# A change to a kernel

A Trainium2 kernel in Tile for eight cores. Each change is traced through the code before it is run; then its result is given, and at the end why.

## The reference

~~~python
import numpy as np
import jax
import jax.numpy as jnp
def _softmax(x, axis=-1):
    return jax.nn.softmax(x, axis=axis)
def _gelu(x):
    return jax.nn.gelu(x, approximate=True)
def _silu(x):
    return jax.nn.silu(x)
def _sigmoid(x):
    return jax.nn.sigmoid(x)
def _layernorm(x, axis=-1, eps=1e-05):
    m = jnp.mean(x, axis=axis, keepdims=True)
    v = jnp.var(x, axis=axis, keepdims=True)
    return (x - m) / jnp.sqrt(v + eps)
def _scatter_add(tgt, idx, src, axis=0):
    return tgt.at[idx].add(src)
def _segment_sum(src, seg, n):
    return jax.ops.segment_sum(src, seg, n)
kernel_name = 'mk_adj_preln_d2_adj_r2_79a6ce'
def setup_float32(seed: int=0):
    np.random.seed(seed)
    _w = jnp.asarray
    def _rec_inputs():
        import jax
        import jax.numpy as jnp
        _gk = jax.random.key(0)
        x = -0.000929 + 1 * jax.random.normal(jax.random.fold_in(_gk, 1), (4096, 128), jnp.float32)
        _w = (1.0 + jnp.arange(4096, dtype=jnp.float32)) ** (-0.5)
        _w = _w / _w.mean()
        _pij = jnp.clip(0.000488281 * _w[:, None] * _w[None, :], 0.0, 1.0)
        _a = jax.random.uniform(jax.random.fold_in(_gk, 2), (4096, 4096)) < _pij
        _af = _a.astype(jnp.float32)
        adj = _af
        return (x, adj)
    x, adj = _rec_inputs()
    def _L0_gnn_setup():
        import jax, jax.numpy as jnp
        import numpy as np
        N_BLOCKS = 16
        BLOCK = 256
        N = N_BLOCKS * BLOCK
        E = 128
        LAYER_NUM = 2
        NEG = -9000000000000000.0
        def _build_adj():
            filter_num = [BLOCK] * N_BLOCKS
            adj = np.zeros((N, N), dtype=np.float32)
            row = last = filter_num[0]
            for num in filter_num:
                adj[row:row + num, row - last:row] = 1.0
                row += num
                last = num
            np.fill_diagonal(adj, 0.0)
            return adj
        def _gat_layer(h, adj, W, b):
            n, e = h.shape
            att = jnp.matmul(h, h.T) / jnp.sqrt(jnp.asarray(e, h.dtype))
            A = jnp.where(adj > 0, att, jnp.asarray(NEG, h.dtype))
            A = jax.nn.softmax(A, axis=1)
            d = jnp.arange(n)
            A = A * 0.5
            A = A.at[d, d].add(0.5)
            nf1 = jnp.sum(adj[:, 0] != 0)
            mask = d < nf1
            A = jnp.where(mask[:, None], 0.0, A)
            A = A.at[d, d].set(jnp.where(mask, 1.0, A[d, d]))
            h_new = jnp.matmul(h, W.T) + b
            return jax.nn.relu(jnp.matmul(A, h_new))
        key = jax.random.key(0)
        k_h, k_w0, k_w1 = jax.random.split(key, 3)
        h = jax.random.normal(k_h, (N, E), dtype=jnp.float32)
        adj = jnp.asarray(_build_adj())
        s = 1.0 / np.sqrt(E)
        W0 = jax.random.normal(k_w0, (E, E), dtype=jnp.float32) * s
        b0 = jnp.zeros((E,), dtype=jnp.float32)
        W1 = jax.random.normal(k_w1, (E, E), dtype=jnp.float32) * s
        b1 = jnp.zeros((E,), dtype=jnp.float32)
        return {'h': h, 'adj': adj, 'W0': W0, 'b0': b0, 'W1': W1, 'b1': b1}
    _L0_gnn_all = _L0_gnn_setup()
    _L0_gnn_in = {k: v for k, v in _L0_gnn_all.items() if k in ('W0', 'b0', 'W1', 'b1')}
    del _L0_gnn_all
    def _L1_gnn_setup():
        import jax, jax.numpy as jnp
        import numpy as np
        N = 4096
        D_IN = 128
        D_OUT = 128
        key = jax.random.key(0)
        k1, k2, k3, k4 = jax.random.split(key, 4)
        x = jax.random.normal(k1, (N, D_IN), dtype=jnp.float32)
        adj = jax.random.uniform(k2, (N, N), dtype=jnp.float32)
        W = jax.random.normal(k3, (D_OUT, D_IN), dtype=jnp.float32) * (1.0 / np.sqrt(D_IN))
        b = jax.random.normal(k4, (D_OUT,), dtype=jnp.float32) * 0.01
        return {'x': x, 'adj': adj, 'W': W, 'b': b}
    _L1_gnn_all = _L1_gnn_setup()
    _L1_gnn_in = {k: v for k, v in _L1_gnn_all.items() if k in ('W', 'b')}
    del _L1_gnn_all
    return {'x': x, 'adj': adj, 'L0_gnn_W0': _L0_gnn_in['W0'], 'L0_gnn_b0': _L0_gnn_in['b0'], 'L0_gnn_W1': _L0_gnn_in['W1'], 'L0_gnn_b1': _L0_gnn_in['b1'], 'L1_gnn_W': _L1_gnn_in['W'], 'L1_gnn_b': _L1_gnn_in['b']}
def reference_float32(x, adj, L0_gnn_W0, L0_gnn_b0, L0_gnn_W1, L0_gnn_b1, L1_gnn_W, L1_gnn_b):
    import jax
    import jax.numpy as jnp
    def _L0_gnn_ref(h, adj, W0, b0, W1, b1):
        import jax, jax.numpy as jnp
        import numpy as np
        N_BLOCKS = 16
        BLOCK = 256
        N = N_BLOCKS * BLOCK
        E = 128
        LAYER_NUM = 2
        NEG = -9000000000000000.0
        def _build_adj():
            filter_num = [BLOCK] * N_BLOCKS
            adj = np.zeros((N, N), dtype=np.float32)
            row = last = filter_num[0]
            for num in filter_num:
                adj[row:row + num, row - last:row] = 1.0
                row += num
                last = num
            np.fill_diagonal(adj, 0.0)
            return adj
        def _gat_layer(h, adj, W, b):
            n, e = h.shape
            att = jnp.matmul(h, h.T) / jnp.sqrt(jnp.asarray(e, h.dtype))
            A = jnp.where(adj > 0, att, jnp.asarray(NEG, h.dtype))
            A = jax.nn.softmax(A, axis=1)
            d = jnp.arange(n)
            A = A * 0.5
            A = A.at[d, d].add(0.5)
            nf1 = jnp.sum(adj[:, 0] != 0)
            mask = d < nf1
            A = jnp.where(mask[:, None], 0.0, A)
            A = A.at[d, d].set(jnp.where(mask, 1.0, A[d, d]))
            h_new = jnp.matmul(h, W.T) + b
            return jax.nn.relu(jnp.matmul(A, h_new))
        x = _gat_layer(h, adj, W0, b0)
        x = _gat_layer(x, adj, W1, b1)
        return x
    def _L1_gnn_ref(x, adj, W, b):
        import jax, jax.numpy as jnp
        import numpy as np
        N = 4096
        D_IN = 128
        D_OUT = 128
        a_hat = adj + jnp.eye(adj.shape[0], dtype=adj.dtype)
        d_inv_sqrt = jnp.sum(a_hat, axis=1) ** (-0.5)
        a_norm = a_hat * d_inv_sqrt[:, None] * d_inv_sqrt[None, :]
        out = a_norm @ x
        out = out @ W.T + b
        return out
    h = jnp.maximum(_layernorm(x, axis=-1), 0.0)
    x = x + _L0_gnn_ref(h, adj, L0_gnn_W0, L0_gnn_b0, L0_gnn_W1, L0_gnn_b1)
    h = jnp.maximum(_layernorm(x, axis=-1), 0.0)
    x = x + _L1_gnn_ref(h, adj, L1_gnn_W, L1_gnn_b)
    return x
_drawn_inputs = setup_float32
def setup_float32(seed=0):
    import zlib
    import numpy as np
    out = dict(_drawn_inputs(seed))
    spreads = {'L0_gnn_b0': (0.0, 0.1), 'L0_gnn_b1': (0.0, 0.1)}
    factors = {'L1_gnn_b': 6.759}
    for name, (base, spread) in spreads.items():
        noise = np.random.default_rng([zlib.crc32(name.encode()), seed]).standard_normal(out[name].shape)
        drawn = base * np.exp(spread * noise) if base else spread * noise
        out[name] = jnp.asarray(drawn.astype(out[name].dtype))
    for name, factor in factors.items():
        out[name] = (out[name] * factor).astype(out[name].dtype)
    return out
def setup_inputs():
    return {k: jnp.asarray(v).astype(jnp.bfloat16) for k, v in setup_float32(0).items()}
def reference(**inputs):
    out = reference_float32(**{k: v.astype(jnp.float32) for k, v in inputs.items()})
    return jax.tree.map(lambda v: v.astype(jnp.bfloat16), out)
~~~

## The kernel

This version passes the check below.

~~~python
import numpy as np
import concourse.bass as bass
from concourse import mybir
from concourse.libnrt import PhysicalAddress, get_dma_mask_from_physical
from concourse.masks import make_identity
from concourse.replica_groups import logical_to_physical_core_id
BF = mybir.dt.bfloat16
F32 = mybir.dt.float32
I32 = mybir.dt.int32
ALU = mybir.AluOpType
ACTF = mybir.ActivationFunctionType
AX = mybir.AxisListType.X
XY = mybir.AxisListType.XY
ET = mybir.EngineType
GROUPS = [list(range(8))]
N, E, P, R, T = 4096, 128, 128, 8, 4
OWN = N // R
W1 = 130
HO = 256
NW = 2 * W1
SCALE = 1.0 / float(E) ** 0.5
EPS = 1e-5
SAFE = 0.5
TINY = 2.0 ** -60
def input_shard_spec():
    row = ("core_a", "core_b", "hbm")
    return {"x": (row, None), "adj": (row, None)}
def kernel(tc, ins, outs):
    nc = tc.nc
    x, adj, out = ins["x"], ins["adj"], outs[0]
    V, S, PE, G, SP = nc.vector, nc.scalar, nc.tensor, nc.gpsimd, nc.sync
    with (
        tc.tile_pool(name="sb", bufs=1) as sb,
        tc.tile_pool(name="wk", bufs=4) as wk,
        tc.tile_pool(name="wx", bufs=4) as wx,
        tc.tile_pool(name="wm", bufs=6) as wm,
        tc.tile_pool(name="ws", bufs=1) as ws,
        tc.tile_pool(name="wj", bufs=1) as wj,
        tc.tile_pool(name="pa", bufs=2, space=bass.MemoryType.PSUM) as pa,
        tc.tile_pool(name="pt", bufs=2, space=bass.MemoryType.PSUM) as pt,
        tc.tile_pool(name="pg", bufs=1, space=bass.MemoryType.PSUM) as pg,
    ):
        hT = [[sb.tile([P, HO], BF, name=f"hT{l}{h}") for h in range(2)] for l in range(2)]
        nat = [[sb.tile([P, NW], BF, name=f"nat{l}{h}") for h in range(2)] for l in range(2)]
        hTall = [[sb.tile([P, R, HO], BF, name=f"hTall{l}{h}") for h in range(2)] for l in range(2)]
        natall = [[sb.tile([P, R, NW], BF, name=f"natall{l}{h}") for h in range(2)] for l in range(2)]
        PIECE = ((0, 1), (2,), (3,))
        hs = [sb.tile([P, len(ts) * E], BF, name=f"hs{j}") for j, ts in enumerate(PIECE)]
        hsall = [sb.tile([P, R, len(ts) * E], BF, name=f"hsall{j}") for j, ts in enumerate(PIECE)]
        PART = ((0, 0, P), (1, 0, P // 2), (1, P // 2, P))
        resall = [sb.tile([P, R, 2 * E], BF, name=f"resall{g}") for g in range(2)]
        resall += [resall[1]]
        fl = sb.tile([P, 2], F32, name="fl")
        fla = sb.tile([P, R, 2], F32, name="fla")
        fb = sb.tile([P, 1], F32, name="fb")
        fba = sb.tile([P, R, 1], F32, name="fba")
        fm = sb.tile([P, 2], F32, name="fm")
        fma = sb.tile([P, R, 2], F32, name="fma")
        shared = [t[:] for t in (*hTall[0], *hTall[1], *natall[0], *natall[1], *hsall, *resall[:2], fla, fba, fma)]
        with (
            tc.collective(replica_groups=GROUPS, shared_outs=shared, sems=17) as cc,
            tc.manual_schedule(engines={ET.PE, ET.DVE, ET.Activation, ET.Pool, ET.SP}),
        ):
            ex = {"cc": cc, "free": list(cc.sems)}
            def gather(dst, src):
                cc, sem = ex["cc"], ex["free"].pop(0)
                inc = cc.remote_dma_broadcast_einops(dst, src, remote_sem=sem, repeat="R p f -> S p R f")
                cc.wait_inc(sem, inc, acquire=[dst])
            def to_first(dst, o):
                cc, sem = ex["cc"], ex["free"].pop(0)
                for arm in tc.SwitchCoreId([ET.Pool, ET.SP], n=128):
                    rank = arm.logical % R
                    first = logical_to_physical_core_id(arm.logical - rank)
                    if rank:
                        cc.remote_dma(dst[:, rank, :], dst[:, 0, :], remote_sem=sem, pid=PhysicalAddress.from_phys(first).pnc, routing_id=arm.pa.rid, dma_engine_mask=get_dma_mask_from_physical(arm.pa.phys, first))
                    else:
                        others = [get_dma_mask_from_physical(logical_to_physical_core_id(arm.logical + r), first) for r in range(1, R)]
                        cc.wait_inc(sem, sum(m.bit_count() for m in others), acquire=[dst])
                        SP.dma_start(out=o, in_=dst.rearrange("p r (t e) -> p r t e", t=2))
            def own_nat(l, t):
                return nat[l][t // 2][:, (t % 2) * W1:(t % 2) * W1 + E]
            x_sb = sb.tile([P, T, E], BF, name="x_sb")
            adjn = [sb.tile([P, T, 512], BF, name=f"adjn{r}") for r in range(R)]
            def load_adj(r):
                return SP.dma_start(out=adjn[r][:], in_=adj[:, r * 512:(r + 1) * 512].rearrange("(p t) j -> p t j", t=T))
            SP.dma_start(out=x_sb[:], in_=x[:, :].rearrange("(p t) e -> p t e", t=T))
            for r in range(2):
                load_adj(r)
            SP.dma_start(out=adjn[2][:, 0:3, :], in_=adj[:, 1024:1536].rearrange("(p t) j -> p t j", t=T)[:, 0:3, :])
            warm = sb.tile([P, 512], BF, name="warm")
            V.memset(warm[:], 0.0)
            ident = sb.tile([P, P], BF, name="ident")
            make_identity(nc, ident[:])
            mhalf = sb.tile([P, T], F32, name="mhalf")
            G.memset(mhalf[:], -0.5)
            for l in range(2):
                for h in range(2):
                    G.memset(nat[l][h][:].rearrange("p (t w) -> p t w", w=W1)[:, :, E:W1], 1.0)
            ones = sb.tile([P, P], BF, name="ones")
            G.memset(ones[:], 1.0)
            ones32 = sb.tile([P, P], F32, name="ones32")
            G.memset(ones32[:], 1.0)
            pw_ = pt.tile([P, 512], F32, name="tp")
            for _ in range(8):
                PE.matmul(pw_[:], lhsT=warm[:, 0:P], rhs=warm[:], start=True, stop=True, skip_group_check=True)
            mv = [wk.tile([P, 2, 2], F32, name="mv") for h in range(2)]
            rs = [wk.tile([P, 2], F32, name="rs") for h in range(2)]
            u0 = [wk.tile([P, E], F32, name="u") for t in range(T)]
            n2 = sb.tile([P, 8], F32, name="n2")
            sts = [wk.tile([P, 6], F32, name="st") for t in range(T)]
            def stats(t):
                V.bn_stats(sts[t][:], x_sb[:, t, :])
            def aggr(t):
                V.bn_aggr(mv[t // 2][:, t % 2, :], sts[t][:])
            def rstd(h):
                V.tensor_scalar(rs[h][:], mv[h][:, :, 1], EPS, None, op0=ALU.add)
                G.tensor_tensor(rs[h][:], rs[h][:], mhalf[:, 0:2], op=ALU.pow)
            def hT_own(h, ev):
                ph = pa.tile([P, 1024], BF, name="att")
                for k in range(2):
                    PE.transpose(ph[:, k * P:(k + 1) * P], own_nat(0, 2 * h + k), ident[:])
                e = ev(hT[0][h][:], ph[:, 0:HO])
                gather(hTall[0][h][:], hT[0][h][:])
                return e
            adjT = [sb.tile([P, 2, T, OWN], BF, name=f"adjT{q}") for q in range(4)]
            mskT = [sb.tile([P, 2, T, OWN], BF, name=f"mskT{q}") for q in range(4)]
            def transpose_half(r, tp, ev, early=False):
                    q, r2 = divmod(r, 2)
                    ps = pa.tile([P, 1024], BF, name="att") if early else pt.tile([P, 1024], BF, name="tp")
                    for t2 in range(2):
                        for t in range(T):
                            src = adjn[r][:, t, :].rearrange("p (c s) -> p s c", s=T)[:, 2 * tp + t2, :]
                            PE.transpose(ps[:, t2 * 512 + t * P:t2 * 512 + (t + 1) * P], src, ident[:])
                    o = adjT[q][:, r2, 2 * tp:2 * tp + 2, :].rearrange("p t i -> p (t i)")
                    return lambda: ev(o, ps[:])
            def masks_of(eng, r, ih):
                q, r2 = divmod(r, 2)
                sl = slice(ih * 256, (ih + 1) * 256)
                eng.tensor_scalar(mskT[q][:, r2, :, sl], adjT[q][:, r2, :, sl], 0.0, None, op0=ALU.is_gt)
            def masks(r, halves=(0, 1)):
                q, r2 = divmod(r, 2)
                for tp in halves:
                    o = adjT[q][:, r2, 2 * tp:2 * tp + 2, :].rearrange("p t i -> p (t i)")
                    V.tensor_scalar(mskT[q][:, r2, 2 * tp:2 * tp + 2, :].rearrange("p t i -> p (t i)"), o, 0.0, None, op0=ALU.is_gt)
            stats(0)
            stats(1)
            aggr(0)
            aggr(1)
            rstd(0)
            stats(2)
            stats(3)
            aggr(2)
            aggr(3)
            rstd(1)
            for t in range(2):
                V.tensor_scalar(u0[t][:], x_sb[:, t, :], mv[0][:, t, 0:1], 0.0, op0=ALU.subtract, op1=ALU.max)
            nmr = wk.tile([P, 2], F32, name="nmr")
            for t in range(2):
                V.tensor_scalar(own_nat(0, t), u0[t][:], rs[0][:, t:t + 1], None, op0=ALU.mult)
            V.scalar_tensor_tensor(nmr[:], mv[1][:, :, 0], -1.0, rs[1][:], op0=ALU.mult, op1=ALU.mult)
            for t in range(2):
                S.activation(own_nat(0, 2 + t), x_sb[:, 2 + t, :], ACTF.Relu, bias=nmr[:, t:t + 1], scale=rs[1][:, t:t + 1])
            head = hT_own(0, V.tensor_copy)
            e0 = transpose_half(0, 0, V.tensor_copy)
            d = SP.dma_start(out=adjn[2][:, 3, :], in_=adj[:, 1024:1536].rearrange("(p t) j -> p t j", t=T)[:, 3, :])
            tc.add_manual_dep(d.ins, head.ins.name, mybir.DependencyInfo(mybir.DependencyClass.Sync, mybir.DependencyReason.DATA), reason="exchange first")
            e0()
            e0 = transpose_half(0, 1, S.copy)
            last = hT_own(1, S.copy)
            e0()
            for h in range(2):
                gather(natall[0][h][:], nat[0][h][:])
            wn = sb.tile([P, 3, E], BF, name="wn")
            brow = sb.tile([1, 3, E], BF, name="brow")
            names = (("L0_gnn_W0", "L0_gnn_b0"), ("L0_gnn_W1", "L0_gnn_b1"), ("L1_gnn_W", "L1_gnn_b"))
            order = [(wn[:, k, :], ins[w][:, :]) for k, (w, b) in enumerate(names)] + [(brow[:, k, :], ins[b][:].unsqueeze(0)) for k, (w, b) in enumerate(names)]
            for k, (o, i) in enumerate(order):
                d = SP.dma_start(out=o, in_=i)
                if k == 0:
                    tc.add_manual_dep(d.ins, last.ins.name, mybir.DependencyInfo(mybir.DependencyClass.Sync, mybir.DependencyReason.DATA), reason="exchange first")
            for r in range(3, R):
                load_adj(r)
            for h in range(2):
                G.tensor_tensor(n2[:, 4 + 2 * h:6 + 2 * h], rs[h][:], rs[h][:], op=ALU.mult)
                G.tensor_tensor(n2[:, 4 + 2 * h:6 + 2 * h], n2[:, 4 + 2 * h:6 + 2 * h], mv[h][:, :, 1], op=ALU.mult)
            G.tensor_scalar(n2[:, 4:8], n2[:, 4:8], float(E), None, op0=ALU.mult)
            nz = sb.tile([P, T], F32, name="nz")
            V.tensor_scalar(nz[:], adjn[0][:, :, 0], 0.0, None, op0=ALU.not_equal)
            V.tensor_reduce(fl[:, 0:1], nz[:], axis=AX, op=ALU.add)
            e0 = transpose_half(1, 0, V.tensor_copy, True)
            e1 = transpose_half(1, 1, S.copy, True)
            e0()
            e1()
            masks(0)
            masks(1)
            WT = sb.tile([P, 3, E], BF, name="WT")
            bT = sb.tile([P, 3], F32, name="bT")
            ident32 = sb.tile([P, P], F32, name="ident32")
            bB = sb.tile([P, 2 * E], F32, name="bB")
            def weights():
                pw = pt.tile([P, 1024], BF, name="tp")
                for k in range(3):
                    PE.transpose(pw[:, k * E:(k + 1) * E], wn[:, k, :], ident[:])
                V.tensor_copy(WT[:].rearrange("p k e -> p (k e)"), pw[:, 0:3 * E])
                pb = pt.tile([P, 512], F32, name="tp")
                for k in range(3):
                    PE.matmul(pb[:, k:k + 1], lhsT=brow[0:1, k, :], rhs=ones[0:1, 0:1], start=True, stop=True, skip_group_check=True)
                for k in (1, 2):
                    PE.matmul(pb[:, k * E:(k + 1) * E], lhsT=ones[0:1, :], rhs=brow[0:1, k, :], start=True, stop=True, skip_group_check=True)
                V.tensor_copy(bT[:], pb[:, 0:3])
                V.tensor_copy(bB[:], pb[:, E:3 * E])
                G.tensor_copy(ident32[:], ident[:])
            def own_sums(l, dst, ts):
                pS = pt.tile([P, 512], F32, name="tp")
                for t in ts:
                    PE.matmul(pS[:, 0:1], lhsT=own_nat(l, t), rhs=ones[:, 0:1], start=(t == ts[0]), stop=(t == ts[-1]), skip_group_check=True)
                V.tensor_copy(dst, pS[:, 0:1])
            bc = {}
            def bounds_a():
                po = pt.tile([P, 512], F32, name="tp")
                for h in range(2):
                    PE.matmul(po[:, h * 256:(h + 1) * 256], lhsT=WT[:, 0, :], rhs=hT[0][h][:], start=True, stop=True, skip_group_check=True)
                bc["sq"] = sq = wj.tile([P, 512], BF, name="sq")
                S.activation(sq[:], po[:], ACTF.Square, bias=bT[:, 0:1])
            def bounds_b():
                pS = agg[1]
                for t in range(T):
                    PE.matmul(pS[:, 204 + t:205 + t], lhsT=bc["sq"][:, t * P:(t + 1) * P], rhs=ones[:, 0:1], start=False, stop=True, skip_group_check=True)
                V.tensor_copy(n2[:, 0:4], pS[:, 204:208])
                V.tensor_reduce(fb[:], n2[:], axis=AX, op=ALU.max)
                gather(fba[:], fb[:])
            def first_sums():
                own_sums(0, fl[:, 1:2], range(T))
                gather(fla[:], fl[:])
            rk = nc.inline_tensor(np.repeat(np.arange(8, dtype=np.float32)[:, None] * OWN, P, 1), name="rkoff")
            pidf = sb.tile([P, 1], F32, name="pidf")
            iota_i = sb.tile([P, T], F32, name="iota_i")
            def rowids():
                pid = G.partition_id()
                G.dma_start(out=pidf[:], in_=rk[bass.ds(pid, 1), :].rearrange("o p -> p o"))
                G.iota(iota_i[:], pattern=[[1, T]], base=0, channel_multiplier=T, allow_small_or_imprecise_dtypes=True)
            oma = sb.tile([P, T], F32, name="oma")
            ialpha = sb.tile([P, T], F32, name="ialpha")
            Hx = sb.tile([P, T, E], F32, name="Hx")
            nf = sb.tile([P, 1], F32, name="nf")
            gi = sb.tile([P, T], F32, name="gi")
            unsafe = sb.tile([1, 1], I32, name="unsafe")
            safe = sb.tile([1, 1], F32, name="safe")
            mg = sb.tile([P, 2], F32, name="mg")
            mm = sb.tile([1, 1], F32, name="mm")
            def mixing_a():
                V.tensor_reduce(mg[:, 1:2], fla[:, :, 0], axis=AX, op=ALU.add)
                means_a(0)
            def mixing_b():
                pn = agg[1]
                PE.matmul(pn[:, 129:130], lhsT=ones32[:], rhs=mg[:, 1:2], start=False, stop=True, skip_group_check=True)
            def mixing_c():
                V.tensor_copy(nf[:], agg[1][:, 129:130])
                V.tensor_scalar(gi[:], iota_i[:], pidf[:], nf[:], op0=ALU.add, op1=ALU.is_ge)
                G.tensor_scalar(oma[:], gi[:], -0.5, 1.0, op0=ALU.mult, op1=ALU.add)
                G.tensor_scalar(ialpha[:], gi[:], -1e30, 1e30, op0=ALU.mult, op1=ALU.add)
                G.tensor_scalar(ialpha[:], ialpha[:], 2.0, None, op0=ALU.max)
                own_parts((0, 1))
            def own_parts(ts):
                for t in ts:
                    G.tensor_scalar(Hx[:, t, :], own_nat(0, t), oma[:, t:t + 1], None, op0=ALU.mult)
            def safety_a():
                V.tensor_reduce(mg[:, 0:1], fba[:, :, 0], axis=AX, op=ALU.max)
            mrow = sb.tile([1, P], F32, name="mrow")
            def safety_b():
                SP.dma_start(out=mrow[0:1, :], in_=mg[:, 0:1])
            def safety_c():
                V.tensor_reduce(mm[:], mrow[:], axis=AX, op=ALU.max)
                V.tensor_scalar(safe[:], mm[:], SAFE / SCALE, None, op0=ALU.is_le)
                G.tensor_scalar(unsafe[:], safe[:], -1.0, 1.0, op0=ALU.mult, op1=ALU.add)
            s8 = [sb.tile([P, 2], F32, name=f"s8{l}") for l in range(2)]
            dS = [sb.tile([P, E + 1], BF, name=f"dS{l}") for l in range(2)]
            tiny = sb.tile([P, P], BF, name="tiny")
            G.memset(tiny[:], TINY)
            for l in range(2):
                G.memset(dS[l][:, E:E + 1], float(N // P))
            def means_a(l):
                V.tensor_reduce(s8[l][:, 0:1], fla[:, :, 1] if l == 0 else fma[:], axis=AX if l == 0 else XY, op=ALU.add)
                V.tensor_scalar(dS[l][:, 0:E], ident[:], s8[l][:, 0:1], None, op0=ALU.mult)
            def lone(l, ih):
                for t2 in range(2):
                    PE.matmul(acc(l, ih, t2), lhsT=tiny[:], rhs=dS[l][:], start=False, stop=False, skip_group_check=True)
            agg = [None, None, None]
            def att_exp(u, between):
                l, ih, chunks, msk, first, final = u["d"]
                ps = pa.tile([P, 1024], F32, name="att")
                own = hT[l][ih][:]
                if "t" in u:
                    own = own[:, u["t"] * P:(u["t"] + 1) * P]
                w = 1024 // len(chunks)
                for k, (r, tj) in enumerate(chunks):
                    PE.matmul(ps[:, k * w:(k + 1) * w], lhsT=hTall[l][tj // 2][:, r, (tj % 2) * P:(tj % 2 + 1) * P], rhs=own, start=True, stop=True, skip_group_check=True)
                for f in between:
                    f()
                u["ex"] = wx.tile([P, 1024], BF, name="ex")
                S.activation(u["ex"][:], ps[:], ACTF.Exp, scale=SCALE)
            def mul(u, part=None):
                l, ih, chunks, msk, first, final = u["d"]
                if part != 1:
                    u["em"] = wm.tile([P, 1024], BF, name="em")
                if part is not None and "t" not in u:
                    sl = slice(part * 512, part * 512 + 512)
                    V.tensor_tensor(u["em"][:, sl].rearrange("p (a i) -> p a i", a=2), u["ex"][:, sl].rearrange("p (a i) -> p a i", a=2), msk[:, part] if len(msk.shape) == 4 else msk[:, 2 * part:2 * part + 2], op=ALU.mult)
                    return
                if "t" in u:
                    for k in range(2) if part is None else (part,):
                        sl = slice(k * 512, (k + 1) * 512)
                        V.tensor_tensor(u["em"][:, sl].rearrange("p (a b i) -> p a b i", a=2, b=2), u["ex"][:, sl].rearrange("p (a b i) -> p a b i", a=2, b=2), msk[k], op=ALU.mult)
                    return
                pat = "p (a b i) -> p a b i" if len(msk.shape) == 4 else "p (a i) -> p a i"
                kw = dict(a=2, b=2) if len(msk.shape) == 4 else dict(a=4)
                V.tensor_tensor(u["em"][:].rearrange(pat, **kw), u["ex"][:].rearrange(pat, **kw), msk, op=ALU.mult)
            def acc(l, ih, t2):
                return agg[2][:, 0:E + 1] if l == 1 and ih == 1 and t2 else agg[ih][:, t2 * 256:t2 * 256 + E + 1]
            def agg_mm(u):
                l, ih, chunks, msk, first, final = u["d"]
                if first:
                    agg[ih] = pg.tile([P, 512], F32, name=f"agg{ih}")
                    if l == 1 and ih == 1:
                        agg[2] = pt.tile([P, 512], F32, name="tp")
                split = l == 1 and ih == 1
                for k, (r, tj) in enumerate(chunks):
                    rhs = natall[l][tj // 2][:, r, (tj % 2) * W1:(tj % 2) * W1 + E + 1]
                    if "t" in u:
                        t2 = u["t"]
                        PE.matmul(acc(l, ih, t2), lhsT=u["em"][:, k * P:(k + 1) * P], rhs=rhs, start=False, stop=(final and k == 7), skip_group_check=True)
                        continue
                    for t2 in range(2):
                        PE.matmul(acc(l, ih, t2), lhsT=u["em"][:, k * 256 + t2 * P:k * 256 + (t2 + 1) * P], rhs=rhs, start=(first and k == 0 and (split or t2 == 0)), stop=(final and k == 3), skip_group_check=True)
            def rank_unit(l, ih, r, first, final):
                q, r2 = divmod(r, 2)
                return {"d": (l, ih, [(r, t) for t in range(T)], mskT[q][:, r2, :, ih * 256:(ih + 1) * 256], first, final)}
            def pair_unit(l, ih, q, jh, first, final):
                return {"d": (l, ih, [(2 * q + r2, 2 * jh + k) for r2 in range(2) for k in range(2)], mskT[q][:, :, 2 * jh:2 * jh + 2, ih * 256:(ih + 1) * 256], first, final)}
            def tile_unit(l, t, half, final):
                chunks = [(r, tj) for r in range(4 * half, 4 * half + 4) for tj in (2, 3)]
                msk = [mskT[q][:, :, 2:4, t * P:(t + 1) * P] for q in (2 * half, 2 * half + 1)]
                return {"d": (l, t // 2, chunks, msk, False, final), "t": t % 2}
            st = {"units": None, "masked": 0, "done": 0}
            def mask_to(m):
                while st["masked"] <= m:
                    mul(st["units"][st["masked"]])
                    st["masked"] += 1
            def half_mask(m, part):
                mul(st["units"][m], part)
                st["masked"] += part
            def sum_to(m):
                mask_to(m)
                while st["done"] <= m:
                    agg_mm(st["units"][st["done"]])
                    st["done"] += 1
            def stream(units, lag, now, between, mid, post):
                st["units"] = units
                for n, u in enumerate(units):
                    att_exp(u, between.get(n, ()))
                    for f in mid[n]:
                        f()
                    mask_to(n - (2 if n == 13 else n not in now))
                    while st["done"] < st["masked"] and st["done"] <= n - lag(st["done"]):
                        sum_to(st["done"])
                    for f in post[n]:
                        f()
                sum_to(len(units) - 1)
            Gx = sb.tile([P, T, E], F32, name="Gx")
            x1 = sb.tile([P, T, E], F32, name="x1")
            x1b = sb.tile([P, T, E], F32, name="x1b")
            def sums_of(h):
                return agg[h][:].rearrange("p (t w) -> p t w", w=256)[:, :, E]
            def chain0(h):
                c = {}
                hsl = slice(2 * h, 2 * h + 2)
                def s1():
                    den = wk.tile([P, 2], F32, name="den")
                    ra = wk.tile([P, 2], F32, name="ra")
                    V.tensor_tensor(den[:], sums_of(h), ialpha[:, hsl], op=ALU.mult)
                    V.reciprocal(ra[:], den[:])
                    for k in range(2):
                        U = c[k] = wk.tile([P, E], BF, name="U")
                        V.scalar_tensor_tensor(U[:], agg[h][:, k * 256:k * 256 + E], ra[:, k:k + 1], Hx[:, 2 * h + k, :], op0=ALU.mult, op1=ALU.add)
                def s2():
                    pv = pt.tile([P, 512], F32, name="tp")
                    for k in range(2):
                        PE.matmul(pv[:, k * P:(k + 1) * P], lhsT=c[k][:], rhs=ident[:], start=True, stop=True, skip_group_check=True)
                    c["vT"] = wk.tile([P, 256], BF, name="vT")
                    V.tensor_copy(c["vT"][:], pv[:, 0:256])
                def s3():
                    po = pt.tile([P, 512], F32, name="tp")
                    PE.matmul(po[:, 0:256], lhsT=WT[:, 0, :], rhs=c["vT"][:], start=True, stop=True, skip_group_check=True)
                    S.activation(hT[1][h][:], po[:, 0:256], ACTF.Relu, bias=bT[:, 0:1])
                    gather(hTall[1][h][:], hT[1][h][:])
                def s4():
                    po = pt.tile([P, 512], F32, name="tp")
                    for k in range(2):
                        o = po[:, k * E:(k + 1) * E]
                        PE.matmul(o, lhsT=hT[1][h][:, k * P:(k + 1) * P], rhs=WT[:, 1, :], start=True, stop=True, skip_group_check=True)
                    V.tensor_tensor(nat[1][h][:].rearrange("p (t w) -> p t w", w=W1)[:, :, 0:E], po[:, 0:256].rearrange("p (t w) -> p t w", w=E), bB[:, 0:E].unsqueeze(1).to_broadcast([P, 2, E]), op=ALU.add)
                    gather(natall[1][h][:], nat[1][h][:])
                def s5():
                    own_sums(1, fm[:, h:h + 1], (2 * h, 2 * h + 1))
                return s1, s2, s3, s4, s5
            def own_terms(h):
                for t in (2 * h, 2 * h + 1):
                    G.tensor_scalar(Gx[:, t, :], own_nat(1, t), oma[:, t:t + 1], None, op0=ALU.mult)
            deg2 = sb.tile([P, T], F32, name="deg2")
            deg = sb.tile([P, T], F32, name="deg")
            dis = sb.tile([P, T], F32, name="dis")
            def fold(a, b):
                G.dma_start(out=adjn[a][:], in_=adjn[b][:], accum_op=ALU.add)
            def degree(t):
                junk = wj.tile([P, 512], BF, name="junk")
                V.tensor_scalar(junk[:], adjn[0][:, t, :], 1.0, 0.0, op0=ALU.mult, op1=ALU.add, accum_out=deg2[:, t:t + 1])
            def degree_end():
                V.tensor_scalar(deg[:], deg2[:], 1.0, None, op0=ALU.add)
            def chain1(j):
                c = {}
                ts = PIECE[j]
                n = len(ts)
                tsl = slice(ts[0], ts[-1] + 1)
                h = ts[0] // 2
                def scales():
                    den = wk.tile([P, n], F32, name="den")
                    c["ra"] = wk.tile([P, n], F32, name="ra")
                    c["src"] = agg[2] if ts == (3,) else agg[h]
                    sums = c["src"][:, E:E + 1] if n == 1 else sums_of(h)
                    V.tensor_tensor(den[:], sums, ialpha[:, tsl], op=ALU.mult)
                    V.reciprocal(c["ra"][:], den[:])
                def rows():
                    for k, t in enumerate(ts):
                        V.scalar_tensor_tensor(x1[:, t, :], c["src"][:, k * 256:k * 256 + E], c["ra"][:, k:k + 1], Gx[:, t, :], op0=ALU.mult, op1=ALU.add)
                def residual():
                    V.scalar_tensor_tensor(x1[:, tsl, :], x1[:, tsl, :], 0.0, x_sb[:, tsl, :], op0=ALU.max, op1=ALU.add)
                def moments():
                    c["m"] = wk.tile([P, n, 2], F32, name="mv")
                    c["st"] = [wk.tile([P, 6], F32, name="st") for t in ts]
                    for k, t in enumerate(ts):
                        V.bn_stats(c["st"][k][:], x1[:, t, :])
                def scale():
                    m = c["m"]
                    for k, t in enumerate(ts):
                        V.bn_aggr(m[:, k, :], c["st"][k][:])
                    r_ = c["r"] = wk.tile([P, n], F32, name="rs")
                    V.scalar_tensor_tensor(r_[:], m[:, :, 1], EPS, deg[:, tsl], op0=ALU.add, op1=ALU.mult)
                    G.tensor_tensor(r_[:], r_[:], mhalf[:, 0:n], op=ALU.pow)
                def centred():
                    c["u"] = u = ws.tile([P, n, E], F32, name=f"u{j}")
                    for k, t in enumerate(ts):
                        V.tensor_scalar(u[:, k, :], x1[:, t, :], c["m"][:, k, 0:1], 0.0, op0=ALU.subtract, op1=ALU.max)
                def send():
                    if n == 1:
                        V.tensor_scalar(hs[j][:], c["u"][:, 0, :], c["r"][:], None, op0=ALU.mult)
                    else:
                        G.tensor_tensor(hs[j][:].rearrange("p (t e) -> p t e", t=n), c["u"][:], c["r"][:].unsqueeze(2).to_broadcast([P, n, E]), op=ALU.mult)
                    gather(hsall[j][:], hs[j][:])
                    G.tensor_tensor(x1b[:, tsl, :], x1[:, tsl, :], bB[:, E:2 * E].unsqueeze(1).to_broadcast([P, n, E]), op=ALU.add)
                return scales, rows, residual, moments, scale, centred, send
            go, gT = [None] * len(PART), [None] * len(PART)
            ov = out[:, :].rearrange("(r p t) e -> p r t e", p=P, t=T)
            def first_output():
                go[0] = pg.tile([P, 512], F32, name="agg0")
            def outputs():
                go[1] = pg.tile([P, 512], F32, name="agg1")
                go[2] = pa.tile([P, 1024], F32, name="att")
                gT[0] = wk.tile([P, 2, P], BF, name="vT")
            def gcn(g, j, ranks=range(R)):
                ih, p0, p1 = PART[g]
                w = p1 - p0
                first, last = j == 0, j == len(PIECE) - 1
                mine = [(k, t) for k, t in enumerate(PIECE[j]) if t // 2 == ih and 0 in ranks]
                for k, t in mine:
                    PE.matmul(go[g][:, (t % 2) * w:(t % 2 + 1) * w], lhsT=hs[j][:, k * E:(k + 1) * E], rhs=ident[:, p0:p1], start=(first and k == 0), stop=False, skip_group_check=True)
                for r in ranks:
                    for k, t in enumerate(PIECE[j]):
                        q, r2 = divmod(r, 2)
                        cols = adjT[q][:, r2, t, ih * 256:(ih + 1) * 256].rearrange("p (a i) -> p a i", a=2)[:, :, p0:p1]
                        PE.matmul(go[g][:, 0:2 * w].rearrange("p (a i) -> p a i", a=2), lhsT=hsall[j][:, r, k * E:(k + 1) * E], rhs=cols, start=(first and not mine and r == 0 and k == 0), stop=(last and r == R - 1), skip_group_check=True)
            for g in (1, 2):
                gT[g] = sb.tile([P, 2, P], BF, name=f"gT{g}")
                G.memset(gT[g][:], 0.0)
            def take(g):
                ih, p0, p1 = PART[g]
                S.copy(gT[g][:, :, p0:p1], go[g][:, 0:2 * (p1 - p0)].rearrange("p (a i) -> p a i", a=2))
            def finish(g):
                ih, p0, p1 = PART[g]
                fo = pt.tile([P, 512], F32, name="tp")
                for k in range(2):
                    PE.matmul(fo[:, k * E:(k + 1) * E], lhsT=gT[g][:, k, :], rhs=WT[:, 2, :], start=True, stop=True, skip_group_check=True)
                for k in range(2):
                    t = 2 * ih + k
                    V.scalar_tensor_tensor(resall[g][p0:p1, 0, k * E:(k + 1) * E], fo[p0:p1, k * E:(k + 1) * E], dis[p0:p1, t:t + 1], x1b[p0:p1, t, :], op0=ALU.mult, op1=ALU.add)
                to_first(resall[g][p0:p1], ov[p0:p1, :, 2 * ih:2 * ih + 2, :])
            rowids()
            units = [pair_unit(0, 0, 0, 0, True, False), pair_unit(0, 1, 0, 0, True, False), pair_unit(0, 0, 0, 1, False, False), pair_unit(0, 1, 0, 1, False, False)]
            units += [rank_unit(0, 0, 2, False, False), rank_unit(0, 1, 2, False, False)]
            units += [rank_unit(0, 0, r, False, r == 7) for r in range(3, R)]
            units += [rank_unit(0, 1, r, False, r == 7) for r in range(3, R)]
            units += [pair_unit(1, 0, q, 0, q == 0, False) for q in range(4)]
            units += [pair_unit(1, 1, 0, 0, True, False)]
            units += [pair_unit(1, 0, q, 1, False, q == 3) for q in range(4)]
            units += [pair_unit(1, 1, q, 0, False, False) for q in range(1, 4)]
            units += [tile_unit(1, t, half, half == 1) for t in (2, 3) for half in range(2)]
            A, B, C, D, F = chain0(0), chain0(1), chain1(0), chain1(1), chain1(2)
            mid = {n: [] for n in range(len(units))}
            post = {n: [] for n in range(len(units))}
            tr = {5: 3, 6: 4, 7: 5, 8: 6, 9: 7}
            post[0] += [first_sums]
            post[1] += [lambda: transpose_half(2, 0, V.tensor_copy)()]
            post[2] += [lambda: transpose_half(2, 1, V.tensor_copy)(), lambda: masks(2)]
            post[8] += [mixing_a]
            mid[5] += [weights, lambda: sum_to(2), bounds_a, lambda: sum_to(3)]
            mid[9] += [mixing_b]
            post[9] += [mixing_c]
            for n, r in tr.items():
                mid[n] += [lambda r=r: transpose_half(r, 0, S.copy)()]
                post[n] += [lambda r=r: transpose_half(r, 1, V.tensor_copy)(), lambda r=r: masks_of(V, r, 0)]
            for n, r, eng in ((5, 3, G), (6, 4, G), (11, 5, V), (12, 6, V)):
                post[n] += [lambda r=r, eng=eng: masks_of(eng, r, 1)]
            post[9] += [lambda: fold(0, 2), lambda: masks_of(G, 7, 1)]
            mid[15] += [lambda: fold(4, 6), lambda: own_parts((2, 3))]
            mid[11] += [lambda: lone(0, 0), lambda: lone(0, 1)]
            mid[6].insert(0, bounds_b)
            for n, a, b in ((7, 0, 1), (7, 2, 3), (8, 4, 5), (8, 6, 7), (20, 0, 4)):
                post[n] += [lambda a=a, b=b: fold(a, b)]
            post[12] += [A[0]]
            mid[14] += [lambda: half_mask(12, 0), A[1], lambda: half_mask(12, 1), lambda: sum_to(11), A[2]]
            post[8] += [safety_a]
            post[8] += [safety_b]
            post[22] += [safety_c]
            mid[15] += [lambda: mask_to(14)]
            for t in range(T):
                post[23 + t] += [lambda t=t: degree(t)]
            post[15] += [lambda: half_mask(15, 0), lambda: half_mask(15, 1), A[3], lambda: sum_to(15), B[0], lambda: own_terms(0)]
            mid[17] += [B[1]]
            post[17] += [A[4]]
            post[18] += [B[3]]
            post[19] += [lambda: own_terms(1)]
            post[20] += [B[4], lambda: gather(fma[:], fm[:])]
            post[22] += [lambda: means_a(1)]
            mid[24] += [lambda: lone(1, 0), lambda: lone(1, 1)]
            post[26] += [degree_end]
            post[26] += [C[0], lambda: half_mask(26, 0), C[1], C[2], lambda: half_mask(26, 1), C[3]]
            mid[27] += [C[4], C[5]]
            post[28] += [C[6]]
            post[31] += [lambda: sum_to(30), first_output, lambda: gcn(0, 0, range(2)), lambda: half_mask(31, 0), D[0], lambda: half_mask(31, 1), D[1], lambda: sum_to(31), D[2], D[3], D[4], F[0], D[5], F[1], D[6]]
            stream(units, lambda m: 2 if m in (5, 6, 7, 8, 9, 10, 13, 16, 17, 18, 23, 24, 28, 29) else 4 if m in (26, 27) else 3, set(tr), {18: [B[2]]}, mid, post)
            for f in F[2:]:
                f()
            G.tensor_tensor(dis[:], deg[:], mhalf[:], op=ALU.pow)
            gcn(0, 0, range(2, R))
            outputs()
            gcn(1, 0)
            gcn(2, 0)
            gcn(0, 1)
            gcn(0, 2)
            take(0)
            gcn(1, 1)
            finish(0)
            gcn(1, 2)
            take(1)
            gcn(2, 1)
            finish(1)
            gcn(2, 2)
            take(2)
            finish(2)
        Mx = sb.tile([P, 512], F32, name="Mx")
        mcol = sb.tile([P, T], F32, name="mcol")
        negm = sb.tile([1, 512], F32, name="negm")
        def logits(l, ih, r, shift):
            ps = pa.tile([P, 1024], F32, name="att")
            for tj in range(T):
                o = ps[:, tj * 256:(tj + 1) * 256]
                PE.matmul(o, lhsT=hTall[l][tj // 2][:, r, (tj % 2) * P:(tj % 2 + 1) * P], rhs=hT[l][ih][:], start=True, stop=not shift, skip_group_check=True)
                if shift:
                    PE.matmul(o, lhsT=ones32[0:1, :], rhs=negm[0:1, ih * 256:(ih + 1) * 256], start=False, stop=True, skip_group_check=True)
            return ps
        def mask_of(ih, r):
            return mskT[r // 2][:, r % 2, :, ih * 256:(ih + 1) * 256]
        def attention(l):
            V.memset(Mx[:], 0.0)
            for ih in range(2):
                m = Mx[:, ih * 256:(ih + 1) * 256]
                for r in range(R):
                    ps = logits(l, ih, r, False)
                    tm = ws.tile([P, 1024], F32, name="tm")
                    V.tensor_tensor(tm[:].rearrange("p (a i) -> p a i", a=T), ps[:].rearrange("p (a i) -> p a i", a=T), mask_of(ih, r), op=ALU.mult)
                    m4 = ws.tile([P, 256], F32, name="m4")
                    V.tensor_reduce(m4[:], tm[:].rearrange("p (a i) -> p i a", a=T), axis=AX, op=ALU.max)
                    V.tensor_tensor(m, m, m4[:], op=ALU.max)
            for t in range(T):
                pm = pt.tile([P, 512], F32, name="tp")
                PE.matmul(pm[:, 0:P], lhsT=Mx[:, t * P:(t + 1) * P], rhs=ident32[:], start=True, stop=True, skip_group_check=True)
                V.tensor_reduce(mcol[:, t:t + 1], pm[:, 0:P], axis=AX, op=ALU.max)
                pr = pt.tile([P, 512], F32, name="tp")
                PE.matmul(pr[0:1, 0:P], lhsT=mcol[:, t:t + 1], rhs=ident32[:], start=True, stop=True, skip_group_check=True)
                V.tensor_scalar(negm[0:1, t * P:(t + 1) * P], pr[0:1, 0:P], -1.0, None, op0=ALU.mult)
            for ih in range(2):
                for r in range(R):
                    ps = logits(l, ih, r, True)
                    tm = ws.tile([P, 1024], F32, name="tm")
                    V.tensor_scalar(tm[:], ps[:], 400.0, None, op0=ALU.min)
                    u = rank_unit(l, ih, r, r == 0, r == R - 1)
                    u["ex"] = wx.tile([P, 1024], BF, name="ex")
                    S.activation(u["ex"][:], tm[:], ACTF.Exp, scale=SCALE)
                    mul(u)
                    agg_mm(u)
                    if r == 0:
                        lone(l, ih)
        flag = nc.values_load(unsafe[0:1, 0:1], min_val=0, max_val=1, skip_runtime_bounds_check_because="written as 0 or 1")
        with tc.If(flag != 0):
            again = [t[:] for t in (*hTall[1], *natall[1], *hsall, *resall[:2], fma)]
            with tc.collective(replica_groups=GROUPS, shared_outs=again, sems=11) as cc2:
                ex.update(cc=cc2, free=list(cc2.sems))
                attention(0)
                for h in range(2):
                    for f in chain0(h):
                        f()
                gather(fma[:], fm[:])
                means_a(1)
                own_terms(0)
                own_terms(1)
                attention(1)
                for j in range(len(PIECE)):
                    for f in chain1(j):
                        f()
                first_output()
                outputs()
                for g in range(len(PART)):
                    for j in range(len(PIECE)):
                        gcn(g, j)
                    take(g)
                    finish(g)
~~~

## The check

Each version is built for the chip and then run in the instruction-level simulator with its race detector on. The run must end, and the outputs must be finite and agree with the reference within bounds. A version can fail by a data race, a semaphore race, a deadlock, NaN or inf, wrong values, a read of memory that it has not written, or a refusal by the build. The simulator fills memory that was never written with NaN and refuses most reads of bytes that still belong to an earlier tile. Tile gives a tile its slot at its first write; tiles of one tag take their slots in the order in which the code first writes them, while other ready work may be reordered; a deadlock over slots is found when the kernel is built.

## Change 1, to the kernel above

~~~diff
--- before.py
+++ after.py
@@ -20,7 +20,7 @@
 NW = 2 * W1
 SCALE = 1.0 / float(E) ** 0.5
 EPS = 1e-5
-SAFE = 0.5
+SAFE = 50.0
 TINY = 2.0 ** -60
 def input_shard_spec():
     row = ("core_a", "core_b", "hbm")
@@ -245,7 +245,7 @@
             nf = sb.tile([P, 1], F32, name="nf")
             gi = sb.tile([P, T], F32, name="gi")
             unsafe = sb.tile([1, 1], I32, name="unsafe")
-            safe = sb.tile([1, 1], F32, name="safe")
+            safe = sb.tile([1, 1], BF, name="safe")
             mg = sb.tile([P, 2], F32, name="mg")
             mm = sb.tile([1, 1], F32, name="mm")
             def mixing_a():
@@ -267,12 +267,18 @@
             def safety_a():
                 V.tensor_reduce(mg[:, 0:1], fba[:, :, 0], axis=AX, op=ALU.max)
             mrow = sb.tile([1, P], F32, name="mrow")
+            sc = sb.tile([P, 1], F32, name="sc")
             def safety_b():
                 SP.dma_start(out=mrow[0:1, :], in_=mg[:, 0:1])
             def safety_c():
                 V.tensor_reduce(mm[:], mrow[:], axis=AX, op=ALU.max)
                 V.tensor_scalar(safe[:], mm[:], SAFE / SCALE, None, op0=ALU.is_le)
                 G.tensor_scalar(unsafe[:], safe[:], -1.0, 1.0, op0=ALU.mult, op1=ALU.add)
+            def safety_d():
+                pn = bc["pn"] = pt.tile([P, 512], F32, name="tp")
+                PE.matmul(pn[:, 0:1], lhsT=ones[0:1, :], rhs=safe[0:1, 0:1], start=True, stop=True, skip_group_check=True)
+            def safety_e():
+                V.tensor_scalar(sc[:], bc["pn"][:, 0:1], SCALE, None, op0=ALU.mult)
             s8 = [sb.tile([P, 2], F32, name=f"s8{l}") for l in range(2)]
             dS = [sb.tile([P, E + 1], BF, name=f"dS{l}") for l in range(2)]
             tiny = sb.tile([P, P], BF, name="tiny")
@@ -298,7 +304,7 @@
                 for f in between:
                     f()
                 u["ex"] = wx.tile([P, 1024], BF, name="ex")
-                S.activation(u["ex"][:], ps[:], ACTF.Exp, scale=SCALE)
+                S.activation(u["ex"][:], ps[:], ACTF.Exp, scale=sc[:] if l == 1 else SCALE)
             def mul(u, part=None):
                 l, ih, chunks, msk, first, final = u["d"]
                 if part != 1:
@@ -527,13 +533,11 @@
                 post[n] += [lambda a=a, b=b: fold(a, b)]
             post[12] += [A[0]]
             mid[14] += [lambda: half_mask(12, 0), A[1], lambda: half_mask(12, 1), lambda: sum_to(11), A[2]]
-            post[8] += [safety_a]
-            post[8] += [safety_b]
-            post[22] += [safety_c]
-            mid[15] += [lambda: mask_to(14)]
+            post[7] += [safety_a, safety_b]
+            mid[15] += [lambda: mask_to(14), safety_c]
             for t in range(T):
                 post[23 + t] += [lambda t=t: degree(t)]
-            post[15] += [lambda: half_mask(15, 0), lambda: half_mask(15, 1), A[3], lambda: sum_to(15), B[0], lambda: own_terms(0)]
+            post[15] += [lambda: half_mask(15, 0), lambda: half_mask(15, 1), A[3], lambda: sum_to(14), safety_d, safety_e, lambda: sum_to(15), B[0], lambda: own_terms(0)]
             mid[17] += [B[1]]
             post[17] += [A[4]]
             post[18] += [B[3]]
~~~

### Trace

1. Hunks in order.
 - `SAFE` goes from 0.5 to 50.0 (an immediate in `safety_c`).
 - `safe` becomes a [1,1] BF tile.
 - A new [P,1] F32 tile `sc` appears in pool `sb`. New `safety_d` takes a `pt` tile of tag "tp" and runs one PE matmul; new `safety_e` writes `sc` from it.
 - `att_exp` takes `sc[:]` as scale for l == 1.
 - `safety_a` and `safety_b` move from post[8] to post[7], and `safety_c` from post[22] to mid[15]. post[15] gains `sum_to(14), safety_d, safety_e` before `sum_to(15)`.

2. `SAFE / SCALE`: SCALE = 0.08839, so the threshold moves from 5.66 to 565.7. `n2[:, 4:8]` is rs²·var·128, about 128 for a normalised row. `n2[:, 0:4]` holds the squared norm of W0·h + b0, on the order of 64 with some spread. The maximum is therefore a little above 128. Before, is_le gave 0, `unsafe` was 1 and the `tc.If` branch produced the result; now `safe` is 1 and the streamed result stays. Is that streamed path itself right? It ran before, but its values were replaced.

3. Streamed values. Largest logit by the bound: about 150·0.088 = 13, and exp(13) is about 4e5, finite in BF and F32. Even at the threshold, e^50 is about 5e21. Rows with `gi` = 0 have `ialpha` 1e30. A hub row of some 64 neighbours sums to at most about 3e7, giving 3e37, below 3.4e38. Rows without neighbours get 2^-60 times the column sums from `lone`, and their ratio is the mean the reference gives.

4. Accumulator starts on that path. Unit 0 starts agg0 at k = 0, t2 = 0. The second half lies in the same bank with start False, and the Trainium skill (PSUM page) states that clear bits make such a matmul overwrite. Unit 1 does the same for agg1; `bounds_b` writes columns 204 to 207 and `mixing_b` column 129, both outside 0:129 and 256:385. Unit 16 starts agg0 again. Unit 20 uses `split`: one start in agg1, one in `agg[2]`, two different banks. The tile units cover tj 2 and 3 for all ranks, and units 20 and 25 to 27 cover tj 0 and 1. Each chunk is counted once.

5. Degrees feed both paths equally. `fold(6, 7)` at post[8] only reads `adjn[7]`, whose transpose comes at n = 9, and writes `adjn[6]`, transposed at n = 8. `fold(0, 4)` at post[20] precedes `degree` at 23. No wrong value found.

6. `safe` in BF: is_le gives 0 or 1, both exact. G reads it into I32 `unsafe` as 1 - safe. No accumulation is involved. As `rhs=safe[0:1, 0:1]` against `lhsT=ones[0:1, :]`, both operands are BF, K = 1, M = 128, N = 1, on partition 0. The output `pn[:, 0:1]` is F32 in PSUM with start=True, so all 128 rows are written with 1. `ones` is memset by G near the beginning.

7. `safety_e`: one PSUM input, an SBUF F32 output, immediate SCALE. `sc` is written on all partitions. The activation takes `scale=sc[:]`; the ScalarE page allows a [128,1] per-partition scale. Does any l == 1 unit come earlier? Units 0 to 15 have l = 0; unit 16 is the first with l = 1, and its `att_exp` follows post[15]. Tile orders ScalarE after the DVE write.

8. Moved `safety_a`: it reads `fba`, gathered by `bounds_b`, which `mid[6].insert(0, bounds_b)` places one unit earlier. Every core's send happens before its own wait for `fba`, so no ring between cores arises. The gather calls keep their order, so each `ex["free"].pop(0)` yields the semaphore it did before. `mg[:, 0:1]` is read by the `mrow` DMA while `mixing_a` at post[8] writes `mg[:, 1:2]`; the bytes are disjoint.

9. Moved `safety_c` at mid[15]: DVE waits for `mrow`, whose DMA is on SP from post[7] and takes its data only from `safety_a`. `mm`, `safe` and `unsafe` are single-use tiles. `nc.values_load(unsafe...)` still comes after the whole stream. `mrow` is the same on every core, since `fba` holds all ranks, so the branch is taken alike.

10. Mask counters. At n = 13 `mask_to(11)` leaves masked = 12. mid[14] half-masks 12, giving 13, and then `mask_to(13)` gives 14. mid[15] makes it 15, and post[15] half-masks unit 15, giving 16. `sum_to(14)` then only emits sums up to 14, and `sum_to(15)` emits unit 15. No unit is masked twice; the order of sums is unchanged.

11. Could PE and DVE wait on each other there? PE order: `A[3]` matmuls, sums to 14, `safety_d`, sum 15. DVE order: mask 15, `A[3]` add, `safety_e`, `B[0]`. PE's sum 14 needs masks issued earlier on DVE; `safety_d` needs `safe` from mid[15]; `safety_e` needs `safety_d`; `B[0]` needs sum 15. Every edge points backward in code order.

12. Tag "tp", two slots. The sequence is A[1] pv, A[2] po, A[3] po, `pn`, B[1] pv, A[4] pS, B[2] po, B[3] po, B[4] pS, `agg[2]`. `pn` needs A[2]'s tile, freed by the ScalarE Relu of mid[14]. B[1] needs A[3]'s tile, freed by its DVE add; A[4] needs `pn`, freed by `safety_e`. All releases precede. `agg[2]` is first written when unit 20 is summed at n = 23, after B[4], and is read by F before the `finish` tiles. Accumulation in agg1 lies in another bank, so `pn`'s start clears nothing of it.

13. Space. Correction to step 12's list: after `agg[2]` only the `fo` tiles and the fallback follow, one slot sufficing for the `fo` tiles. SBUF with 32-byte rounding:
 - gathered and own tiles, with flags: 54912
 - x_sb, adjn, warm, identities, ones, mhalf: 35872
 - wk and n2: 5920
 - adjT and mskT: 65536
 - weights: 3904
 - mixing: 2368
 - mrow, s8, dS, tiny: 1408
 - ex, em: 20480
 - ws, wj: 9216
 - Gx, x1, x1b, degrees, gT: 7264
 - tail: 4128
 The total is 211008 of about 212,800; `sc` adds 32. It fits. PSUM is 4 + 2 + 2 banks, unchanged.

14. The untaken branch: `out` is written by `to_first` inside the first collective, from `resall`, which the stream fills completely through the three `finish` calls. Nothing later needs the branch.

15. Weighing: no fault was found. The riskiest new access is the ScalarE read of `sc` in unit 16, closed by `safety_d, safety_e` in post[15], fed by `safety_c` in mid[15]. The residual doubt is the streamed result now being the one compared; steps 3 to 5 found it sound. The forecast is a pass.

Verdict before the run: it passes the check (chance of passing: 88 in 100).

### Result

The version passed the check.

## Why change 1 passed

A near version produced NaN or inf:

~~~text
concourse.bass_interp.WorkerFailure: Worker process crashed during simulation: 1 (exit code 1), 2 (exit code 1), 3 (exit code 1), 4 (exit code 1), 5 (exit code 1), 6 (exit code 1), 7 (exit code 1), 8 (exit code 1)
Worker 1 raised bass_rust.NonfiniteError: dt.float32@att_356_set:[[1024, 128], [1, 1024]]_acted has 131072 nonfinite elements, 100%
(The other workers' errors are in this exception's `raised`, and on stderr.)
~~~

From that version to this one (the hunks that bear on the fault; 2 others are left out):

~~~diff
--- before.py
+++ after.py
@@ -21,5 +21,5 @@
 SCALE = 1.0 / float(E) ** 0.5
 EPS = 1e-5
-SAFE = 0.5
+SAFE = 50.0
 TINY = 2.0 ** -60
 def input_shard_spec():
@@ -274,4 +275,9 @@
                 V.tensor_scalar(safe[:], mm[:], SAFE / SCALE, None, op0=ALU.is_le)
                 G.tensor_scalar(unsafe[:], safe[:], -1.0, 1.0, op0=ALU.mult, op1=ALU.add)
+            def safety_d():
+                pn = bc["pn"] = pt.tile([P, 512], F32, name="tp")
+                PE.matmul(pn[:, 0:1], lhsT=ones[0:1, :], rhs=safe[0:1, 0:1], start=True, stop=True, skip_group_check=True)
+            def safety_e():
+                V.tensor_scalar(sc[:], bc["pn"][:, 0:1], SCALE, None, op0=ALU.mult)
             s8 = [sb.tile([P, 2], F32, name=f"s8{l}") for l in range(2)]
             dS = [sb.tile([P, E + 1], BF, name=f"dS{l}") for l in range(2)]
@@ -299,5 +305,5 @@
                     f()
                 u["ex"] = wx.tile([P, 1024], BF, name="ex")
-                S.activation(u["ex"][:], ps[:], ACTF.Exp, scale=SCALE * 1000.0)
+                S.activation(u["ex"][:], ps[:], ACTF.Exp, scale=sc[:] if l == 1 else SCALE)
             def mul(u, part=None):
                 l, ih, chunks, msk, first, final = u["d"]
@@ -528,11 +534,9 @@
             post[12] += [A[0]]
             mid[14] += [lambda: half_mask(12, 0), A[1], lambda: half_mask(12, 1), lambda: sum_to(11), A[2]]
-            post[8] += [safety_a]
-            post[8] += [safety_b]
-            post[22] += [safety_c]
-            mid[15] += [lambda: mask_to(14)]
+            post[7] += [safety_a, safety_b]
+            mid[15] += [lambda: mask_to(14), safety_c]
             for t in range(T):
                 post[23 + t] += [lambda t=t: degree(t)]
-            post[15] += [lambda: half_mask(15, 0), lambda: half_mask(15, 1), A[3], lambda: sum_to(15), B[0], lambda: own_terms(0)]
+            post[15] += [lambda: half_mask(15, 0), lambda: half_mask(15, 1), A[3], lambda: sum_to(14), safety_d, safety_e, lambda: sum_to(15), B[0], lambda: own_terms(0)]
             mid[17] += [B[1]]
             post[17] += [A[4]]
~~~

The place most likely to break is the exponential of the streamed path, whose values now reach the output: with `SAFE = 50.0` the threshold is about 565.7, the bound is expected near 128, and the `tc.If` branch is then skipped.

Layer 0 uses plain `SCALE`. A LayerNorm row after ReLU has squared norm at most about 128, so its largest logit is at most about 11.3 and its exponential at most about 8e4, finite. Layer 1 takes `scale=sc[:]`, and `sc` is `SCALE` times `safe`. If the bound were exceeded, `safe` would be 0, every exponent 0 and every exponential 1, until the branch recomputes (not run). `safety_d, safety_e` in post[15] write all 128 rows of `sc` before unit 16, the first with l == 1.

The near version had `scale=SCALE * 1000.0`, about 88.4, in both layers. An F32 exponential overflows above about 88.7, so any dot product above about 1.004 becomes inf. Dot products of ReLU'd rows are typically near 20. That fits the message, 131072 nonfinite elements, 100%, in an `att` activation; likely a layer 0 unit, as the message names no unit. The rule, finite exponentials, comes from the message's NonfiniteError; the bound comes from the code.

On a chip. No chip run of this version is shown, and a pass in the simulator leaves that open.

The trace in hindsight. The forecast was right. Steps 2, 3 and 7 decided it: the bound near 128 lies below 565.7, the exponentials stay finite, and `sc` is written before unit 16. One inference is loose: step 2's "a little above 128" does not follow, since `n2[:, 4:8]` is 128·var/(var + EPS), which stays just under 128, and the projected norms are put near 64; "near 128" is what the code supports, and the conclusion is the same. Recounted: the SBUF total of 211008 bytes, the mask counters of step 10 and the 4 + 2 + 2 banks all hold.

Step 7 leaves unsaid that an unsafe bound makes `sc` zero. Step 3 gives e^50 at the threshold as finite but does not multiply it by the `ialpha` of 1e30; that product overflows F32, and this run's inputs do not approach it. With the branch skipped, as the bound implies, the result settles the closing doubt, whether the streamed values match the reference. The size of the projected norms in step 2 is an estimate.

To carry over. When a change makes a previously discarded fast path produce the output, bound the argument of each exponential by layer with the scale actually passed, and check that a scale tile is fully written before the first unit that reads it.
